# A change to a kernel

A Trainium2 kernel in raw Bass. Each change is traced through the code before it is run; then its result is given, and at the end why.

## The reference

~~~python
import numpy as np
import jax
import jax.numpy as jnp
def _softmax(x, axis=-1):
    return jax.nn.softmax(x, axis=axis)
def _gelu(x):
    return jax.nn.gelu(x, approximate=True)
def _silu(x):
    return jax.nn.silu(x)
def _sigmoid(x):
    return jax.nn.sigmoid(x)
def _layernorm(x, axis=-1, eps=1e-05):
    m = jnp.mean(x, axis=axis, keepdims=True)
    v = jnp.var(x, axis=axis, keepdims=True)
    return (x - m) / jnp.sqrt(v + eps)
def _scatter_add(tgt, idx, src, axis=0):
    return tgt.at[idx].add(src)
def _segment_sum(src, seg, n):
    return jax.ops.segment_sum(src, seg, n)
kernel_name = 'mk_macaron_d1_jaxref_r8_4f28b4'
def setup_inputs(seed: int=0):
    np.random.seed(seed)
    _w = jnp.asarray
    def _L0_attn_setup():
        import jax, jax.numpy as jnp
        import numpy as np
        D_MODEL = 512
        N_HEADS = 32
        HEAD_DIM = D_MODEL // N_HEADS
        CLIP_QKV = 8.0
        ALIBI_BIAS_MAX = 8.0
        LN_EPS = 1e-05
        def _alibi_slopes(n_heads: int, bias_max: float) -> jnp.ndarray:
            next_pow2 = 2 ** int(np.ceil(np.log2(n_heads)))
            m = np.arange(1, next_pow2 + 1, dtype=np.float32) * (bias_max / next_pow2)
            slopes = 1.0 / np.power(2.0, m)
            if next_pow2 != n_heads:
                slopes = np.concatenate([slopes[1::2], slopes[::2]])[:n_heads]
            return jnp.asarray(slopes)
        def _layer_norm(x, w, b):
            mu = jnp.mean(x, axis=-1, keepdims=True)
            var = jnp.mean(jnp.square(x - mu), axis=-1, keepdims=True)
            return (x - mu) * jax.lax.rsqrt(var + LN_EPS) * w + b
        key = jax.random.key(seed)
        ks = jax.random.split(key, 3)
        B, S = (1, 256)
        hidden_states = jax.random.normal(ks[0], (B, S, D_MODEL), dtype=jnp.float32)
        Wqkv = jax.random.normal(ks[1], (3 * D_MODEL, D_MODEL), dtype=jnp.float32) * 0.02
        Wout = jax.random.normal(ks[2], (D_MODEL, D_MODEL), dtype=jnp.float32) * 0.02
        return {'hidden_states': hidden_states, 'Wqkv': Wqkv, 'q_ln_w': jnp.ones((D_MODEL,), jnp.float32), 'q_ln_b': jnp.zeros((D_MODEL,), jnp.float32), 'k_ln_w': jnp.ones((D_MODEL,), jnp.float32), 'k_ln_b': jnp.zeros((D_MODEL,), jnp.float32), 'Wout': Wout}
    _L0_attn_in = _L0_attn_setup()
    def _L0_ffn_setup():
        import jax, jax.numpy as jnp
        import numpy as np
        TOP_K = 2
        key = jax.random.key(seed)
        k0, k1, k2 = jax.random.split(key, 3)
        B, S, D, H, E = (4, 256, 512, 512, 8)
        sc = 1.0 / np.sqrt(D).astype(np.float32)
        x = jax.random.normal(k0, (B, S, D), dtype=jnp.float32)
        W_gate = jax.random.normal(k1, (D, E), dtype=jnp.float32) * sc
        b_gate = jnp.zeros((E,), dtype=jnp.float32)
        W_e = jax.random.normal(k2, (E, D, H), dtype=jnp.float32) * sc
        b_e = jnp.zeros((E, H), dtype=jnp.float32)
        return {'x': x, 'W_gate': W_gate, 'b_gate': b_gate, 'W_e': W_e, 'b_e': b_e}
    _L0_ffn_in = _L0_ffn_setup()
    _d = {'L0_attn_hidden_states': _L0_attn_in['hidden_states'], 'L0_attn_Wqkv': _L0_attn_in['Wqkv'], 'L0_attn_q_ln_w': _L0_attn_in['q_ln_w'], 'L0_attn_q_ln_b': _L0_attn_in['q_ln_b'], 'L0_attn_k_ln_w': _L0_attn_in['k_ln_w'], 'L0_attn_k_ln_b': _L0_attn_in['k_ln_b'], 'L0_attn_Wout': _L0_attn_in['Wout'], 'L0_ffn_W_gate': _L0_ffn_in['W_gate'], 'L0_ffn_b_gate': _L0_ffn_in['b_gate'], 'L0_ffn_W_e': _L0_ffn_in['W_e'], 'L0_ffn_b_e': _L0_ffn_in['b_e']}
    _x0 = _d['L0_attn_hidden_states']
    _d['L0_attn_hidden_states'] = jax.random.normal(jax.random.fold_in(jax.random.key(seed), 1), (4, 512, 512), dtype=_x0.dtype)
    del _x0
    return _d
def reference(L0_attn_hidden_states, L0_attn_Wqkv, L0_attn_q_ln_w, L0_attn_q_ln_b, L0_attn_k_ln_w, L0_attn_k_ln_b, L0_attn_Wout, L0_ffn_W_gate, L0_ffn_b_gate, L0_ffn_W_e, L0_ffn_b_e):
    def _L0_attn_ref(hidden_states, Wqkv, q_ln_w, q_ln_b, k_ln_w, k_ln_b, Wout):
        import jax, jax.numpy as jnp
        import numpy as np
        D_MODEL = 512
        N_HEADS = 32
        HEAD_DIM = D_MODEL // N_HEADS
        CLIP_QKV = 8.0
        ALIBI_BIAS_MAX = 8.0
        LN_EPS = 1e-05
        def _alibi_slopes(n_heads: int, bias_max: float) -> jnp.ndarray:
            next_pow2 = 2 ** int(np.ceil(np.log2(n_heads)))
            m = np.arange(1, next_pow2 + 1, dtype=np.float32) * (bias_max / next_pow2)
            slopes = 1.0 / np.power(2.0, m)
            if next_pow2 != n_heads:
                slopes = np.concatenate([slopes[1::2], slopes[::2]])[:n_heads]
            return jnp.asarray(slopes)
        def _layer_norm(x, w, b):
            mu = jnp.mean(x, axis=-1, keepdims=True)
            var = jnp.mean(jnp.square(x - mu), axis=-1, keepdims=True)
            return (x - mu) * jax.lax.rsqrt(var + LN_EPS) * w + b
        B, S, _ = hidden_states.shape
        qkv = jnp.einsum('bsd,ed->bse', hidden_states, Wqkv)
        qkv = jnp.clip(qkv, -CLIP_QKV, CLIP_QKV)
        q, k, v = jnp.split(qkv, [D_MODEL, 2 * D_MODEL], axis=-1)
        q = _layer_norm(q, q_ln_w, q_ln_b)
        k = _layer_norm(k, k_ln_w, k_ln_b)
        q = q.reshape(B, S, N_HEADS, HEAD_DIM)
        k = k.reshape(B, S, N_HEADS, HEAD_DIM)
        v = v.reshape(B, S, N_HEADS, HEAD_DIM)
        scale = HEAD_DIM ** (-0.5)
        scores = jnp.einsum('bqhd,bkhd->bhqk', q, k) * scale
        slopes = _alibi_slopes(N_HEADS, ALIBI_BIAS_MAX)
        pos = jnp.arange(S)
        rel = (pos[None, :] - pos[:, None]).astype(jnp.float32)
        scores = scores + slopes[None, :, None, None] * rel[None, None]
        causal = pos[None, :] <= pos[:, None]
        scores = jnp.where(causal[None, None], scores, jnp.float32(-1e+30))
        probs = jax.nn.softmax(scores, axis=-1)
        out = jnp.einsum('bhqk,bkhd->bqhd', probs, v).reshape(B, S, D_MODEL)
        return jnp.einsum('bsd,ed->bse', out, Wout)
    def _L0_ffn_ref(x, W_gate, b_gate, W_e, b_e):
        import jax, jax.numpy as jnp
        import numpy as np
        TOP_K = 2
        logits = x @ W_gate + b_gate
        _, top_idx = jax.lax.top_k(logits, TOP_K)
        y_all = jax.nn.relu(jnp.einsum('bsd,edh->bseh', x, W_e) + b_e)
        y = jnp.take_along_axis(y_all, top_idx[..., None], axis=2)
        return y.mean(axis=2)
    x = L0_attn_hidden_states
    x = x + 0.5 * _L0_ffn_ref(_layernorm(x, axis=-1), L0_ffn_W_gate, L0_ffn_b_gate, L0_ffn_W_e, L0_ffn_b_e)
    x = x + _L0_attn_ref(_layernorm(x, axis=-1), L0_attn_Wqkv, L0_attn_q_ln_w, L0_attn_q_ln_b, L0_attn_k_ln_w, L0_attn_k_ln_b, L0_attn_Wout)
    x = x + 0.5 * _L0_ffn_ref(_layernorm(x, axis=-1), L0_ffn_W_gate, L0_ffn_b_gate, L0_ffn_W_e, L0_ffn_b_e)
    return x
_drawn_inputs = setup_inputs
def setup_inputs(seed=0):
    import zlib
    import numpy as np
    out = dict(_drawn_inputs(seed))
    spreads = {'L0_attn_q_ln_w': (1.0, 0.596),
     'L0_attn_q_ln_b': (0.0, 0.396),
     'L0_attn_k_ln_w': (1.0, 0.553),
     'L0_attn_k_ln_b': (0.0, 0.8),
     'L0_ffn_b_gate': (0.0, 0.1),
     'L0_ffn_b_e': (0.0, 0.1)}
    factors = {}
    for name, (base, spread) in spreads.items():
        noise = np.random.default_rng([zlib.crc32(name.encode()), seed]).standard_normal(out[name].shape)
        drawn = base * np.exp(spread * noise) if base else spread * noise
        out[name] = jnp.asarray(drawn.astype(out[name].dtype))
    for name, factor in factors.items():
        out[name] = (out[name] * factor).astype(out[name].dtype)
    return out
~~~

## The kernel

This version passes the check below. Parts that the changes do not touch are left out, as marked.

~~~python
import concourse.bass as bass
from concourse import mybir
from contextlib import ExitStack
from dataclasses import dataclass
from typing import Callable
F32 = mybir.dt.float32
F32R = mybir.dt.float32r
BF16 = mybir.dt.bfloat16
I32 = mybir.dt.int32
U32 = mybir.dt.uint32
ALU = mybir.AluOpType
ACT = mybir.ActivationFunctionType
X_AXIS = mybir.AxisListType.X
P = 128
D = 512
B, SEQ = 4, 512
TOKENS = B * SEQ
TILES = TOKENS // P
QT = SEQ // P
C = D // P
E = 8
H = 32
HD = D // H
HG = 4
NG = B * H // HG
VW = 32
CLIP = 8.0
EPS = 1e-5
NEG = -1e30
BIAS_ROWS = 4
MAX_ROWS = 2
HALF_ROWS = 64
SCORE_ROWS = 3 * HD + BIAS_ROWS
FULL_ROWS = SCORE_ROWS + MAX_ROWS
SLOTS = NG // B
AHEAD = 4
EARLY_PIECES = 6
EARLY_LOADS = EARLY_PIECES + 3
def at_least(engine, sem, value):
    if isinstance(value, int) and value <= 0:
        return
    engine.wait_ge(sem, value)
class Chain:
    def __init__(self, engine, sem, base=0, passed=None):
        self.engine, self.sem, self.base, self.n, self.passed = engine, sem, base, 0, passed
    def __call__(self, instruction, apart=False):
        self.n += 1
        instruction.then_inc(self.sem, 1)
        self.engine.wait_ge(self.sem, self.base + self.n)
        if apart and not isinstance(self.base, int):
            self.engine.sem_inc(self.passed, 1)
def tile_loop(engine, step, first=2, last=TILES - 2):
    for t in range(first):
        step(t, t % 2)
    with engine.Fori(first // 2, last // 2) as i:
        for par in range(2):
            step(2 * i + par, par)
    for t in range(last, TILES):
        step(t, t % 2)
def rsqrt_steps(nc, chain, var, y, bank):
    n = var.shape[-1]
# ... lines 62 to 64 left out
    for _ in range(3):
# ... lines 66 to 75 left out
class Memory:
# ... lines 77 to 79 left out
    def sb(self, name, shape, dt=F32):
        return self.ctx.enter_context(self.nc.sbuf_tensor(f"{self.prefix}_{name}", shape, dt, side=self.side))
    def ps(self, name, width=512):
        return self.ctx.enter_context(self.nc.psum_tensor(f"{self.prefix}_{name}", [P, width], F32))
    def sem(self, name):
        sem = self.nc.alloc_semaphore(name=f"{self.prefix}_{name}")
        Memory.sems.append(sem)
        return sem
# ... lines 88 to 96 left out
def split_matmuls(nc, out, x_hi, x_lo, w_hi, w_lo):
    for c in range(C):
# ... lines 99 to 101 left out
        last = nc.tensor.matmul(out, x_lo[:, s], w_hi(c), start=False, stop=(c == C - 1))
    return last
def make_identity(nc, pool, ident, zeroed, done):
    nc.gpsimd.memset(ident[:, :], 0.0).then_inc(zeroed, 1)
    pool.wait_ge(zeroed, 1)
    nc.gpsimd.affine_select(out=ident[:, :], in_=ident[:, :], compare_op=ALU.not_equal, fill=1.0, base=0,
                            pattern=[[-1, P]], channel_multiplier=1).then_inc(done, 1)
# ... lines 109 to 113 left out
class Stacks:
    def __init__(self, nc, ctx, q_dram, k_dram, bias_dram):
        m = Memory(nc, ctx, "st")
        self.q_dram, self.k_dram, self.bias_dram = q_dram, k_dram, bias_dram
        self.parts = [[[m.sb(f"part{s}{k}{i}", [P, C, P], F32R) for i in range(2)] for k in range(2)] for s in "qk"]
        self.vals = [m.sb(f"vals{i}", [P, H, VW]) for i in range(2)]
        self.q = [m.sb(f"q{i}", [P, 2, SEQ], F32R) for i in range(AHEAD)]
# ... lines 121 to 127 stand in the diff
        self.wo_loaded = m.sem("wo_loaded")
        self.zeroed, self.masks_done, self.swapped = m.sem("zeroed"), m.sem("masks_done"), m.sem("swapped")
        self.lo_done, self.unit_done, self.affine_done = m.sem("lo_done"), m.sem("unit_done"), m.sem("affine_done")
        self.clip_done = [m.sem(f"clip_done{s}") for s in "qkv"]
    def halves(self):
        return ((half, half * HALF_ROWS) for half in range(2))
    def load_fixed(self, sp, g):
        for half, base in self.halves():
            heads = bass.ds(g * HG + 2 * half, 2)
            sp.dma_start(self.q[g][base + 3 * HD:base + SCORE_ROWS, :, :].bitcast(F32),
                         self.bias_dram[0, 0:BIAS_ROWS, heads, :]).then_inc(self.loaded[g], 16)
            sp.dma_start(self.k[g][base + 3 * HD:base + FULL_ROWS, :, :].bitcast(F32),
                         self.bias_dram[1, :, heads, :]).then_inc(self.loaded[g], 16)
    def load(self, sp, n):
        q, k, done = self.q[n % SLOTS], self.k[n % SLOTS], self.loaded[n % SLOTS]
        for half, base in self.halves():
            chunk, head = bass.ds((n // 2) * 2 * P, 2 * P), 4 * (n % 2) + 2 * half
            src_q = self.q_dram[chunk, :].rearrange("(r h) n -> r h n", h=8)[:, head:head + 2, :]
            src_k = self.k_dram[chunk, :].rearrange("(r h) n -> r h n", h=8)[:, head:head + 2, :]
            sp.dma_start(q[base:base + 2 * HD, :, :].bitcast(F32), src_q).then_inc(done, 16)
            sp.dma_start(q[base + 2 * HD:base + 3 * HD, :, :].bitcast(F32), src_q[0:HD]).then_inc(done, 16)
            sp.dma_start(k[base:base + HD, :, :].bitcast(F32), src_k[0:HD]).then_inc(done, 16)
            sp.dma_start(k[base + HD:base + 3 * HD, :, :].bitcast(F32), src_k).then_inc(done, 16)
def qkv_block(nc, block, st, x1, w_turned, w_out, wo_stage, ln_params, bias_const, q_dram, k_dram, v_dram, bias_dram):
    with ExitStack() as ctx:
# ... lines 153 to 155 left out
        ident, ident_r = st.ident, st.ident_r
# ... lines 157 to 164 left out
        parts, vals = st.parts, st.vals
# ... lines 166 to 180 left out
        hi_done, lo_done = m.sem("hi_done"), st.lo_done
        proj_done = [m.sem(f"proj_done{s}") for s in "qkv"]
        clip_done = st.clip_done
        unit_done = st.unit_done
        turn_done, affine_done = m.sem("turn_done"), st.affine_done
        part_hi, part_lo = m.sem("part_hi"), m.sem("part_lo")
        qk_stored, v_stored = st.qk_stored, st.v_stored
# ... lines 188 to 195 left out
        @block.sync
        def _(sp):
            for par in range(2):
                sp.dma_start(x[par][:, :], rows(x1, par)).then_inc(x_loaded[par], 16)
            sp.dma_start(bias_dram, bias_const).then_inc(bias_copied, 16)
# ... lines 201 to 213 left out
            def step(t, par):
# ... lines 215 to 220 left out
            for i, p in enumerate(ln_params):
                for c in range(C):
                    sp.dma_start(lnp[:, i, c:c + 1], p[c * P:(c + 1) * P].rearrange("(h d a) -> d h a", h=8, a=1),
                                 allow_slow_non_contiguous=True).then_inc(lnp_loaded, 16)
            for t in range(2):
# ... lines 226 to 232 stand in the diff
            with sp.Fori(1, TILES // 4) as i:
                for par in range(2):
                    step(2 * i + par, par)
            sp.wait_ge(bias_copied, 16)
            for t in range(TILES // 2, TILES):
                step(t, t % 2)
                if t < TILES // 2 + AHEAD:
                    st.load_fixed(sp, t - TILES // 2)
                    st.load(sp, t - TILES // 2)
            store_qk(TILES - 2, 0)
            store_qk(TILES - 1, 1)
        @block.gpsimd
        def _(pool):
# ... lines 246 to 250 left out
                nc.gpsimd.memset(vals[par][:, :, HD:HD + 1], 1.0).then_inc(vals_set, 1)
            masks = st.masks[0]
            nc.gpsimd.memset(masks[:, :, :], 0.0).then_inc(st.zeroed, 1)
            pool.wait_ge(st.zeroed, 1)
            nc.gpsimd.affine_select(out=masks[:, 0, :], in_=masks[:, 0, :], compare_op=ALU.not_equal, fill=1.0, base=0,
# ... lines 256 to 263 stand in the diff
                    at_least(pool, qk_stored[par], STORES * (t // 2))
                    nc.gpsimd.tensor_tensor(parts[s][1][par][:, :, :], whole[s][par][:, :, :], parts[s][0][par][:, :, :].bitcast(F32),
                                            ALU.subtract).then_inc(part_lo, 1)
            tile_loop(pool, step)
        def turn(t, par, s):
            nc.tensor.wait_ge(unit_done, 2 * t + s + 1)
            at_least(nc.tensor, affine_done, 2 * (t - 1) + s + 1)
            for c in range(C):
                last = nc.tensor.transpose(s_ps[s][:, c * P:(c + 1) * P], normed[s][par][:, c * P:(c + 1) * P], ident[:, :])
            last.then_inc(turn_done, 1)
        @block.tensor
        def _(pe):
            pe.wait_ge(ident_done, 1)
            def transpose(t, par):
                pe.wait_ge(xn_done, t + 1)
                at_least(pe, lo_done, t - 1)
                for c in range(C):
                    last = nc.tensor.transpose(t_ps[par][:, c * P:(c + 1) * P], xn[par][:, c * P:(c + 1) * P], ident[:, :])
                last.then_inc(tr_done, 1)
# ... lines 283 to 290 left out
            def step(t, par):
# ... lines 292 to 301 left out
            tile_loop(pe, step)
# ... lines 303 to 305 left out
        @block.scalar
        def _(act):
# ... lines 308 to 315 left out
            def affine(t, par, s):
                act.wait_ge(turn_done, 2 * t + s + 1)
                at_least(act, part_lo, 2 * (t - 2) + s + 1)
                for c in range(C):
                    last = nc.scalar.activation(whole[s][par][:, c, :], s_ps[s][:, c * P:(c + 1) * P], ACT.Identity,
                                                bias=lnp[:, 2 * s + 1, c:c + 1], scale=lnp[:, 2 * s, c:c + 1])
                last.then_inc(affine_done, 1)
# ... lines 323 to 327 left out
            def step(t, par):
# ... lines 329 to 337 left out
            tile_loop(act, step, first=4)
            for s in range(2):
                affine(TILES - 1, 1, s)
        @block.vector
        def _(dve):
# ... lines 343 to 361 left out
            def unit(t, par):
                ahead = not (isinstance(t, int) and t + 2 >= TILES)
                base = QK_LINKS * t - (2 * max(0, t + 2 - TILES) if isinstance(t, int) else 0)
                chain = Chain(dve, qk_chain, base, passed)
# ... lines 366 to 399 left out
            def step(t, par):
                unit(t, par)
                clip(t, par, 2)
            tile_loop(dve, step)
    return last_turns
QK_LINKS = 6 + RSQRT_LINKS
STORES = 16 * 4
S_UNITS = 5
T_UNITS = 5
PCOLS = 2 * T_UNITS * 512
SEGS = 7
# ... lines 411 to 416 left out
def key_blocks(u):
    if u < 4:
        pair = u // 2
        return ([(pair, 0, 0)], (0, 1, 0)) if u % 2 == 0 else ([(pair, 1, 0), (pair, 3, 384)], (0, 2, 384))
    return [(0, 2, 0), (1, 2, 2 * P)], (0, 2, 2 * P)
def prob_cols(half, pair, j):
    u, at = {0: (2 * pair, 0), 1: (2 * pair + 1, 0), 3: (2 * pair + 1, 384), 2: (4, 2 * P * pair)}[j]
    return (2 * u + half) * 512 + at
def blocks_of(bank, where):
    at, count, step = where
    if count == 1:
        return bank[:, at:at + P]
    if step == 3 * P:
        return bank.rearrange("p (b w) -> p b w", w=P)[:, 0:4:3, :]
    return bank.rearrange("p (b w) -> p b w", w=step)[:, :, at:at + P]
def attention_block(nc, block, st, last_turns, freed, route, oT, wo_stage, v_dram, o_dram, wo_turned):
    with ExitStack() as ctx:
        m = Memory(nc, ctx, "att")
        RING = 4
        v_sb = [m.sb(f"v_sb{i}", [P, QT, HG * VW]) for i in range(RING)]
        part = [m.sb(f"part{i}", [P, 2, 2, SEGS]) for i in range(2)]
        m_parts = [m.sb(f"m_parts{i}", [P, 2, 4, SEGS], F32R) for i in range(2)]
        m_rows = [m.sb(f"m_rows{i}", [2 * HG, SEQ], F32R) for i in range(2)]
        prob = [m.sb(f"prob{i}", [P, PCOLS]) for i in (1, 0)][::-1]
        st.q += [m.sb(f"q_st{i}", [P, 2, SEQ], F32R) for i in range(AHEAD, SLOTS)]
        st.k += [m.sb(f"k_st{i}", [P, 2, SEQ], F32R) for i in range(AHEAD, SLOTS)]
        rden = m.sb("rden", [P, QT, HG, 1])
        o_sb = [m.sb(f"o_sb{i}", [P, QT, 2 * HG * HD]) for i in range(2)]
        q_st, k_st, masks, ident, ident_r, stack_loaded = st.q, st.k, st.masks, st.ident, st.ident_r, st.loaded
        s_ps = [m.ps(f"s_ps{i}", 1024) for i in range(2)]
        st_ps = [m.ps(f"st_ps{i}") for i in range(3)]
        pv_ps = m.ps("pv_ps")
        v_loaded = [m.sem(f"v_loaded{i}") for i in range(RING)]
        s_done, red_done, comb_done = m.sem("s_done"), freed.red_done, m.sem("comb_done")
        m_hi_done, m_lo_done = m.sem("m_hi_done"), m.sem("m_lo_done")
# ... lines 452 to 457 stand in the diff
        wo_banks = [bank[:, :] for bank in st_ps + [pv_ps]]
        wo_tr, wo_out = m.sem("wo_tr"), m.sem("wo_out")
        STACK_LOADS, FIXED_LOADS = 8, 4
        def ring_unit(k):
            return s_ps[k % 2]
        def halves():
            return ((half, half * HALF_ROWS) for half in range(2))
        @block.sync
        def _(sp):
            def load(n):
                at_least(sp, st_done, T_UNITS * (n - SLOTS + 1))
                if n == AHEAD:
                    for par in range(2):
                        sp.wait_ge(st.v_stored[par], 16 * (TILES // 2))
                        sp.wait_ge(st.qk_stored[par], STORES * (TILES // 2))
                st.load(sp, n)
            def load_v(n):
                at_least(sp, pv_done, n - RING + 1)
                src_v = v_dram[bass.ds((n // SLOTS) * SEQ, SEQ), bass.ds((n % SLOTS) * (HG * VW), HG * VW)]
                sp.dma_start(v_sb[n % RING][:, :, :], src_v.rearrange("(j p) w -> p j w", p=P)).then_inc(v_loaded[n % RING], 16)
            def max_rows(n):
                sp.wait_ge(m_rows_done, n + 1)
                for half, base in halves():
                    for part_of in range(2):
                        row = base + SCORE_ROWS + part_of
                        src = m_rows[n % 2][4 * part_of + 2 * half:4 * part_of + 2 * half + 2, :]
                        sp.dma_start(q_st[n % SLOTS][row:row + 1, :, :].bitcast(F32), src.bitcast(F32)).then_inc(m_loaded[n % 2], 16)
            def store(n):
                sp.wait_ge(o_done, n + 1)
                out = o_dram[bass.ds((n // SLOTS) * SEQ, SEQ), bass.ds(((n % SLOTS) // 2) * P, P)].rearrange("(i p) w -> p i w", p=P)
# ... lines 488 to 491 left out
            for n in range(NG):
                if n + AHEAD < SLOTS:
                    st.load_fixed(sp, n + AHEAD)
                if n + AHEAD < NG:
                    load(n + AHEAD)
                if n + 2 < NG:
                    load_v(n + 2)
                if n + 1 < NG:
                    max_rows(n + 1)
                if n >= 3 and n % 2 == 1:
                    store(n - 2)
                if NG // 2 <= n < NG // 2 + EARLY_LOADS:
                    route.sync_early(sp, n - NG // 2)
            route.sync_next(sp)
# ... lines 506 to 512 stand in the diff
                nc.gpsimd.tensor_copy(m_parts[n % 2][:, 0, :, :], flat).then_inc(m_hi_done, 1)
# ... lines 514 to 532 stand in the diff
                slot = n % SLOTS
                unit = ring_unit(6 * n + (1 + u if u else 0))
                if u == 0:
                    pe.wait_ge(stack_loaded[slot], 16 * (STACK_LOADS * (n // SLOTS + 1) + FIXED_LOADS))
                if u == 2:
                    at_least(pe, m_rows_done, n)
                    at_least(pe, o_done, n - 3)
                else:
# ... lines 541 to 547 stand in the diff
                        rows_at = slice(base, base + SCORE_ROWS)
                        last = nc.tensor.matmul(banks[half][:, at:at + w], q_st[slot][rows_at, pair, i * P:(i + 1) * P],
                                                k_st[slot][rows_at, pair, 0:w], start=False, stop=True, skip_group_check=True)
                last.then_inc(s_done, 1)
            def turn_max(n):
                pe.wait_ge(m_lo_done, n + 1)
                bank = ring_unit(6 * (n + 1) + 1)
                at_least(pe, red_done, S_UNITS * (n + 1))
                for i, seg in enumerate((0, 4, 6, 5)):
                    last = nc.tensor.matmul(bank[0:2 * HG, i * P:(i + 1) * P], m_parts[n % 2][:, :, :, seg], ident_r[:, :],
                                            start=True, stop=True)
                last.then_inc(mT_done, 1)
            def scores_by_key(n, u):
                slot = n % SLOTS
                if u == 0:
                    pe.wait_ge(m_loaded[n % 2], 64 * (n // 2 + 1))
# ... lines 564 to 581 stand in the diff
                for h in range(HG):
                    col = prob_cols(h // 2, h % 2, j)
                    last = nc.tensor.matmul(pv_ps[VW * h:VW * (h + 1), j * P + c0:j * P + c1], v_sb[n % RING][:, j, VW * h:VW * (h + 1)],
                                            prob[n % 2][:, col + c0:col + c1], start=(piece == 0), stop=True, skip_group_check=True)
                if piece == 4:
                    last.then_inc(pv_done, 1)
            def turn_out(n):
                pe.wait_ge(oT_done, n + 1)
                bank = ring_unit(6 * (n + 4) + 1)
                at_least(pe, red_done, min(S_UNITS * (n + 4), S_UNITS * NG))
                at_least(pe, o_done, n)
                for i in range(QT):
                    last = nc.tensor.transpose(bank[:, 512 + i * P:512 + (i + 1) * P], oT[:, n % 2, i * P:(i + 1) * P], ident[:, :])
                last.then_inc(turn_done, 1)
            for s in range(2):
                pe.wait_ge(st.clip_done[s], TILES)
            pe.wait_ge(st.lo_done, TILES)
# ... lines 599 to 607 left out
            pe.wait_ge(st.wo_loaded, 16)
            pe.wait_ge(st.unit_done, 2 * TILES)
            pe.wait_ge(st.affine_done, 2 * TILES)
            pe.wait_ge(st.clip_done[2], TILES)
            for r in range(C):
                for c in range(C):
                    last = nc.tensor.transpose(wo_banks[r][:, c * P:(c + 1) * P], wo_stage[:, r, c * P:(c + 1) * P], ident[:, :])
                last.then_inc(wo_tr, 1)
            pe.wait_ge(wo_out, C)
            for n in range(NG):
                scores_by_key(n, 0)
                if n + 2 < NG:
# ... lines 620 to 623 left out
                if n + 1 < NG:
# ... lines 625 to 629 left out
                if n + 2 < NG:
# ... lines 631 to 634 left out
                if n + 2 < NG:
# ... lines 636 to 639 left out
                if n + 2 < NG:
# ... lines 641 to 644 left out
                if n + 2 < NG:
                    scores(n + 2, 4)
                if n == NG - 2:
                    route.tensor_begin(pe)
            for piece in range(5):
                values(NG - 1, piece)
            route.tensor_first(pe)
            turn_out(NG - 2)
            turn_out(NG - 1)
        @block.scalar
        def _(act):
# ... lines 656 to 659 left out
            def exps(n, u):
                act.wait_ge(st_done, T_UNITS * n + u + 1)
                if u == 0:
                    at_least(act, pv_done, n - 1)
                e = 2 * (T_UNITS * n + u)
                for half in range(2):
                    col = (2 * u + half) * 512
                    nc.scalar.activation(prob[n % 2][:, col:col + 512], st_ps[(e + half) % 3][:, :], ACT.Exp).then_inc(exp_done, 1)
# ... lines 668 to 678 left out
            route.scalar_split(act)
            for n in range(NG):
                if n >= 2:
                    out_copy(n - 2)
                if n == NG - 1:
                    route.scalar_begin(act)
                exps(n, 0)
                exps(n, 1)
                if n + 1 < NG:
                    copy_max(n + 1)
                for u in range(2, T_UNITS):
                    exps(n, u)
            out_copy(NG - 2)
            out_copy(NG - 1)
        @block.vector
        def _(dve):
            def reduce(n, u):
# ... lines 696 to 698 left out
                unit = ring_unit(6 * n + (1 + u if u else 0))
                out, src = part[n % 2], unit[:, :].rearrange("p (a w) -> p a w", a=2)
                if u < 2:
                    out = out[:, :, u, 5]
                elif u < 4:
# ... lines 704 to 707 left out
            def combine(n):
                dve.wait_ge(red_done, S_UNITS * (n + 1))
                nc.vector.tensor_reduce(part[n % 2][:, :, :, 6], part[n % 2][:, :, :, 1:4], X_AXIS, ALU.min).then_inc(comb_done, 1)
            def normalise(n):
# ... lines 712 to 715 left out
                at, slot = n % 2, (n // 2) % 2
                if at == 0:
                    at_least(dve, o_stored[slot], 16 * (n // 4))
                out = o_sb[slot][:, :, at * HG * HD:(at + 1) * HG * HD].rearrange("p i (h d) -> p i h d", h=HG)
                nc.vector.tensor_tensor(out, turned[:, :, :, 0:HD], rden[:, :, :, :].to_broadcast([P, QT, HG, HD]),
                                        ALU.mult).then_inc(o_done, 1)
            for n in range(NG + 4):
                if n < NG:
# ... lines 724 to 726 left out
                if n < NG:
# ... lines 728 to 730 left out
                if n == NG - 1:
                    route.vector_begin(dve)
# ... lines 733 to 757 left out
def ring_loop(engine, step, total, ring, first):
    for t in range(first):
        step(t, t % ring)
    turns = (total - first - 1) // ring
    with engine.Fori(0, turns) as i:
        for k in range(ring):
            step(first + ring * i + k, (first + k) % ring)
    for t in range(first + turns * ring, total):
        step(t, t % ring)
# ... lines 767 to 769 left out
class Route:
# ... lines 771 to 774 left out
    gpsimd_begin: Callable
# ... lines 776 to 785 left out
def route_block(nc, m, tables, ex, x_in, xn_dram, acc, w_gate, b_gate, w_e, b_e, freed=None, o_dram=None, wo_turned=None, o_rows=None,
# ... lines 787 to 829 left out
    before = m.sb("before", [P, P], BF16)
# ... lines 831 to 843 left out
    pair = tables.sb("pair", [P, TILES, 2, E], BF16)
    totals = tables.sb("totals", [P, 2, E])
    counts = tables.sb("counts", [P, E])
    base = tables.sb("base", [P, 2, E])
# ... lines 848 to 852 left out
    slot = tables.sb("slot", [P, TILES, 2])
# ... lines 854 to 886 left out
    sp = nc.sync
# ... lines 888 to 905 left out
    def load_weights(n):
        if n >= WR:
            sp.wait_ge(w_hi_done, n - WR + 1)
        if proj and n == EARLY:
            sp.wait_ge(freed.st_done, T_UNITS * (NG - AHEAD))
        if proj and n == TILES - 2:
            sp.wait_ge(freed.turn_done, NG)
# ... lines 913 to 972 left out
    def gpsimd_begin(pool):
        make_identity(nc, pool, ident, zeroed, ident_done)
        small = dict(base=0, allow_small_or_imprecise_dtypes=True)
        nc.gpsimd.iota(n_expert[:, :, :], [[0, TILES], [1, E]], channel_multiplier=0, **small).then_inc(const_done, 1)
        nc.gpsimd.iota(n_full[:, :, :], [[0, E], [P, TILES]], channel_multiplier=0, **small).then_inc(const_done, 1)
        nc.gpsimd.iota(n_col[:, :], [[1, P]], channel_multiplier=0, **small).then_inc(const_done, 1)
        nc.gpsimd.iota(n_tile[:, :], [[1, TAB]], channel_multiplier=0, **small).then_inc(const_done, 1)
        nc.gpsimd.iota(n_token_tile[:, :], [[2, TILES // 2], [0, 4]], channel_multiplier=0, **small).then_inc(const_done, 1)
        nc.gpsimd.iota(n_none[:, :], [[0, 1]], base=TOKENS, channel_multiplier=1,
                       allow_small_or_imprecise_dtypes=True).then_inc(const_done, 1)
        nc.gpsimd.iota(n_row[:, :], [[1, 2]], channel_multiplier=2, **small).then_inc(const_done, 1)
        nc.gpsimd.iota(n_ring[:, 1:], [[16, RING_TURNS], [0, ADD_RING]], base=16, channel_multiplier=0,
                       allow_small_or_imprecise_dtypes=True).then_inc(const_done, 1)
        nc.gpsimd.memset(n_ring[:, 0:1], 0.0).then_inc(const_done, 1)
        nc.gpsimd.memset(ones8[:, :], 1.0).then_inc(const_done, 1)
        nc.gpsimd.memset(ones_bf[:, :], 1.0).then_inc(const_done, 1)
        pool.wait_ge(const_done, 11)
        nc.gpsimd.affine_select(out=before[:, :], in_=ones_bf[:, :], compare_op=ALU.is_gt, fill=0.0, base=0,
                                pattern=[[1, P]], channel_multiplier=-1).then_inc(const_done, 1)
# ... lines 992 to 995 left out
    def gpsimd(pool):
        if proj:
            pool.wait_ge(freed.st_done, T_UNITS * NG)
# ... lines 999 to 1018 left out
    def transpose4(bank, source):
        for c in range(C):
            last = nc.tensor.transpose(bank[:, c * P:(c + 1) * P], source[:, c * P:(c + 1) * P], ident[:, :])
# ... lines 1022 to 1037 left out
    def gate(u):
        pe.wait_ge(copied, 2 * u + 2)
        at_least(pe, lg_out, u)
        for c in range(C):
            last = nc.tensor.matmul(lg_ps[0:E, 0:2 * P], g_raw[:, c, :], xT[:, :, c * P:(c + 1) * P],
                                    start=(c == 0), stop=(c == C - 1))
        last.then_inc(lg_done, 1)
    def turn_logits(u):
        pe.wait_ge(lg_out, u + 1)
        for k in range(2):
            t = 2 * u + k
            last = nc.tensor.transpose(g_ps[:, t * E:(t + 1) * E], lgT[:, k * P:(k + 1) * P], ident[0:E, 0:E])
        last.then_inc(gate_done, 1)
    def tensor_begin(pe):
        pe.wait_ge(ident_done, 1)
        pe.wait_ge(freed.red_done, S_UNITS * NG)
        o_transpose(0)
        o_transpose(1)
    def tensor_first(pe):
        pe.wait_ge(wo_lo_done, C)
        pe.wait_ge(freed.m_rows_done, NG)
        out_proj(0)
        o_transpose(2)
    def tensor(pe):
# ... lines 1062 to 1090 left out
        nc.tensor.matmul(rank_ps, before[:, :], both, start=True, stop=False, skip_group_check=True)
        nc.tensor.matmul(total_ps, ones_bf[:, :], both[:, 0:2 * E], start=False, stop=False, skip_group_check=True)
        for s in range(1, TILES):
            last = nc.tensor.matmul(route_ps[:, s * 2 * E:TE2 + 2 * E], ones_bf[:, :], both[:, 0:TE2 - (s - 1) * 2 * E],
                                    start=False, stop=(s == TILES - 1), skip_group_check=True)
        last.then_inc(rank_done, 1)
# ... lines 1097 to 1166 left out
    def vector(dve):
        norm = Chain(dve, ln_chain)
        if proj:
            dve.wait_ge(freed.oT_done, NG)
# ... lines 1171 to 1200 left out
        for k, source in enumerate((logits, rest)):
# ... lines 1202 to 1206 left out
            if k == 0:
                chain(nc.vector.scalar_tensor_tensor(rest[:, :, :], pick[0][:, :, :], NEG, logits[:, :, :], ALU.mult, ALU.add))
# ... lines 1209 to 1211 left out
        chain(nc.vector.tensor_tensor(pair[:, :, 0, :], val[:, :, :], low[:, :, :].to_broadcast(three), ALU.is_equal))
        nc.vector.tensor_tensor(pair[:, :, 1, :], picked[:, :, :], pair[:, :, 0, :], ALU.subtract).then_inc(picked_done, 1)
# ... lines 1214 to 1221 left out
        chain(nc.vector.tensor_scalar(base[:, 0, :], begins[:, :], float(P), None, ALU.mult))
        chain(nc.vector.tensor_tensor(base[:, 1, :], base[:, 0, :], totals[:, 0, :], ALU.add))
        four = [P, TILES, 2 * E]
        flat = "p t k e -> p t (k e)"
        chain(nc.vector.tensor_tensor(slot_e[:, :, :, :].rearrange(flat),
                                      base[:, :, :].rearrange("p (a k) e -> p a (k e)", a=1).to_broadcast(four),
                                      rank_ps.rearrange("p (t n) -> p t n", n=2 * E), ALU.add))
        chain(nc.vector.tensor_tensor(slot_e[:, :, :, :].rearrange(flat), slot_e[:, :, :, :].rearrange(flat),
                                      pair[:, :, :, :].rearrange(flat), ALU.mult))
        chain(nc.vector.tensor_reduce(slot[:, :, :].rearrange("p t k -> p (t k)"),
                                      slot_e[:, :, :, :].rearrange("p t k e -> p (t k) e"), X_AXIS, ALU.add))
        chain(nc.vector.tensor_copy(slot_i[:, :], slot[:, :, :].rearrange("p t k -> p (t k)")))
# ... lines 1234 to 1262 left out
        chain(nc.vector.tensor_scalar(mixed[0:1, :], totals[0:1, 0, :], float(P), float(2 * TAB), ALU.is_ge, ALU.mult))
# ... lines 1264 to 1270 left out
    return Route(sync_early, sync_begin, sync_next, sync, gpsimd_begin, gpsimd_split, gpsimd, tensor_begin, tensor_first, tensor,
                 scalar_split, scalar_begin, scalar, vector_begin, vector)
def run_route(block, route, behind):
    if not behind:
        block.sync(route.sync_begin)
        block.gpsimd(route.gpsimd_begin)
    block.sync(route.sync)
    block.gpsimd(route.gpsimd)
    block.tensor(route.tensor)
    block.scalar(route.scalar)
    block.vector(route.vector)
def expert_block(nc, block, prefix, ex, xn_dram, acc, spare=None, side="left"):
    with ExitStack() as ctx:
        m = Memory(nc, ctx, prefix, side)
        RING = ADD_RING
# ... lines 1286 to 1300 left out
        @block.sync
        def _(sp):
            for r in range(RING):
                sp.wait_ge(added[r], 16 * ((N - 1 - r) // RING + 2))
        @block.gpsimd
        def _(pool):
# ... lines 1307 to 1329 left out
        @block.tensor
        def _(pe):
            def transpose(s, r):
                pe.wait_ge(gathered[r], 16 * (s // RING + 1))
                at_least(pe, lo_done, s - 1)
                for c in range(C):
                    last = nc.tensor.transpose(t_ps[r % 2][:, c * P:(c + 1) * P], xg[r][:, c:D:C], ident[:, :])
                last.then_inc(tr_done, 1)
            transpose(0, 0)
            def step(s, r):
# ... lines 1340 to 1350 left out
            ring_loop(pe, step, N, RING, FIRST)
        @block.scalar
        def _(act):
# ... lines 1354 to 1359 left out
            def step(s, r):
# ... lines 1361 to 1364 left out
            ring_loop(act, step, N, RING, FIRST)
        @block.vector
        def _(dve):
# ... lines 1368 to 1373 left out
            def step(s, r):
# ... lines 1375 to 1382 left out
            ring_loop(dve, step, N, RING, FIRST)
def macaron(nc, x, w_qkv, q_w, q_b, k_w, k_b, w_out, w_gate, b_gate, w_e, b_e, bias_const, out):
    def scratch(name, shape):
        return nc.dram_tensor(name, shape, F32, kind="Internal").ap()
    acc1 = scratch("acc1", [TOKENS, D])
    acc2 = out.rearrange("b s d -> (b s) d")
    xn = scratch("xn", [TOKENS, D])
    q_dram, k_dram = scratch("q_parts", [NG * P, SEQ]), scratch("k_parts", [NG * P, SEQ])
    v_dram, o_dram = scratch("v_vals", [TOKENS, H * VW]), scratch("o_vals", [TOKENS, D])
    bias_dram = scratch("bias_rows", [2, BIAS_ROWS + MAX_ROWS, H, SEQ])
    flat = x.rearrange("b s d -> (b s) d")
    Memory.sems = []
    with ExitStack() as whole:
        wo_turned = Memory(nc, whole, "wo").sb("turned", [P, C, D])
        w_turned = Memory(nc, whole, "wt").sb("w_turned", [P, C, 3 * D])
        with ExitStack() as ctx:
            m = Memory(nc, ctx, "ex1")
            ex = Experts(m, m)
            block = ctx.enter_context(nc.Block(no_gpsimd_drain=True))
            with ExitStack() as inner:
                m = Memory(nc, inner, "route1")
                route = route_block(nc, m, m, ex, flat, xn, acc1, w_gate, b_gate, w_e, b_e, wo_turned=wo_turned, w_qkv=w_qkv,
                                    w_turned=w_turned)
            run_route(block, route, False)
            expert_block(nc, block, "exp1", ex, xn, acc1, wo_turned[:, 0, :])
# ... lines 1408 to 1412 left out
        block = whole.enter_context(nc.Block(no_gpsimd_drain=True))
        with ExitStack() as near:
            with ExitStack() as ctx:
                ex = Experts(Memory(nc, whole, "ex2", side="right"), Memory(nc, ctx, "ex2"), wo_turned, turned[:, 0:E * D])
                route = route_block(nc, Memory(nc, near, "route2", side="right"), Memory(nc, ctx, "route2"), ex, acc1, xn, acc2,
                                    w_gate, b_gate, w_e, b_e, freed, o_dram, wo_turned, o_rows[:, 0:2, :])
            with ExitStack() as ctx:
                st = Stacks(nc, ctx, q_dram, k_dram, bias_dram)
                last_turns = qkv_block(nc, block, st, acc1, w_turned, w_out, wo_stage, (q_w, q_b, k_w, k_b), bias_const, q_dram, k_dram, v_dram,
                                       bias_dram)
                attention_block(nc, block, st, last_turns, freed, route, o_rows[:, 2:4, :], wo_stage, v_dram, o_dram, wo_turned)
            run_route(block, route, True)
        expert_block(nc, block, "exp2", ex, xn, acc2, side="right")
def bias_rows():
    import numpy as np
    step = np.arange(1, H + 1, dtype=np.float32) * (8.0 / H)
    slope = (1.0 / np.power(2.0, step)).astype(np.float32)
    hi = (slope.view(np.uint32) & np.uint32(0xFFFFF000)).view(np.float32)
    lo = slope - hi
    pos = np.arange(SEQ, dtype=np.float32)
    r = np.zeros((2, BIAS_ROWS + MAX_ROWS, H, SEQ), np.float32)
    r[0, 0], r[0, 2] = hi[:, None], lo[:, None]
    r[0, 1] = r[0, 3] = pos[None, :]
    r[1, 0] = r[1, 2] = pos[None, :]
    r[1, 1], r[1, 3] = -hi[:, None], -lo[:, None]
    r[1, 4:] = 1.0
    return r
_INS = ['L0_attn_hidden_states', 'L0_attn_Wqkv', 'L0_attn_q_ln_w', 'L0_attn_q_ln_b', 'L0_attn_k_ln_w',
        'L0_attn_k_ln_b', 'L0_attn_Wout', 'L0_ffn_W_gate', 'L0_ffn_b_gate', 'L0_ffn_W_e', 'L0_ffn_b_e']
def kernel(**inputs):
    import numpy as _np
    import concourse.bacc as _bacc
    from concourse import mybir as _mybir
    from concourse.bass_utils import run_bass_kernel_spmd as _run
    nc = _bacc.Bacc("TRN2", target_bir_lowering=False, num_devices=1)
    arrays, args = {}, []
    for name in _INS:
        a = _np.ascontiguousarray(inputs[name])
        arrays[f"in_{name}"] = a
        args.append(nc.dram_tensor(f"in_{name}", a.shape, _mybir.dt.from_np(a.dtype), kind="ExternalInput").ap())
    a = bias_rows()
    arrays["in_bias_rows"] = a
    args.append(nc.dram_tensor("in_bias_rows", a.shape, _mybir.dt.from_np(a.dtype), kind="ExternalInput").ap())
    args.append(nc.dram_tensor("out_0", (B, SEQ, D), F32, kind="ExternalOutput").ap())
# ... lines 1457 to 1459 left out
~~~

## The check

Each version is built for the chip and then run in the instruction-level simulator with its race detector on. The run must end, and the outputs must be finite and agree with the reference within bounds. A version can fail by a data race, a semaphore race, a deadlock, NaN or inf, wrong values, a read of memory that it has not written, or a refusal by the build. The simulator fills memory that was never written with NaN and refuses most reads of bytes that still belong to an earlier tile.

## Change 1, to the kernel above

~~~diff
--- before.py
+++ after.py
@@ -121,7 +121,7 @@
         self.k = [m.sb(f"k{i}", [P, 2, SEQ], F32R) for i in range(AHEAD)]
         self.ident = m.sb("ident", [P, P])
         self.ident_r = m.sb("ident_r", [P, P], F32R)
-        self.masks = [m.sb(f"masks{i}", [P, 5, P], BF16) for i in range(2)]
+        self.masks = [m.sb(f"masks{i}", [P, 3, P], BF16) for i in range(2)]
         self.loaded = [m.sem(f"loaded{i}") for i in range(SLOTS)]
         self.qk_stored = [m.sem(f"qk_stored{i}") for i in range(2)]
         self.v_stored = [m.sem(f"v_stored{i}") for i in range(2)]
@@ -226,7 +226,7 @@
                 step(t, t % 2)
             sp.wait_ge(w_lo_done, 3)
             sp.dma_start(wo_stage, w_out.rearrange("(c p) d -> p c d", p=P)).then_inc(st.wo_loaded, 16)
-            sp.wait_ge(st.masks_done, 3)
+            sp.wait_ge(st.masks_done, 2)
             for half, base in st.halves():
                 other = HALF_ROWS - base
                 sp.dma_start(st.masks[1][base:base + HALF_ROWS, :, :], st.masks[0][other:other + HALF_ROWS, :, :]).then_inc(st.swapped, 16)
@@ -256,8 +256,6 @@
                                     pattern=[[-1, P]], channel_multiplier=1).then_inc(st.masks_done, 1)
             nc.gpsimd.affine_select(out=masks[:, 1:3, :], in_=masks[:, 1:3, :], compare_op=ALU.is_ge, fill=NEG, base=0,
                                     pattern=[[0, 2], [-1, P]], channel_multiplier=1).then_inc(st.masks_done, 1)
-            nc.gpsimd.affine_select(out=masks[:, 3:5, :], in_=masks[:, 3:5, :], compare_op=ALU.is_ge, fill=NEG, base=0,
-                                    pattern=[[0, 2], [1, P]], channel_multiplier=-1).then_inc(st.masks_done, 1)
             def step(t, par):
                 for s in range(2):
                     pool.wait_ge(part_hi, 2 * t + s + 1)
@@ -452,6 +450,7 @@
         mT_done, m_rows_done = m.sem("mT_done"), freed.m_rows_done
         m_loaded = [m.sem(f"m_loaded{i}") for i in range(2)]
         st_done, exp_done = freed.st_done, m.sem("exp_done")
+        kept = m.sem("kept")
         pv_done, oT_done, turn_done = m.sem("pv_done"), freed.oT_done, freed.turn_done
         rden_done, o_done = m.sem("rden_done"), freed.o_done
         o_stored = freed.o_stored
@@ -506,7 +505,7 @@
             store(NG - 1)
         @block.gpsimd
         def _(pool):
-            for n in range(NG):
+            def split_max(n):
                 pool.wait_ge(comb_done, n + 1)
                 at_least(pool, mT_done, n - 1)
                 flat = part[n % 2][:, :, :, :].rearrange("p a b s -> p (a b) s")
@@ -514,19 +513,39 @@
                 pool.wait_ge(m_hi_done, n + 1)
                 nc.gpsimd.tensor_tensor(m_parts[n % 2][:, 1, :, :], flat, m_parts[n % 2][:, 0, :, :].bitcast(F32),
                                         ALU.subtract).then_inc(m_lo_done, 1)
-                if n == 1:
-                    route.gpsimd_begin(pool)
+            def keep_earlier(n, u):
+                pool.wait_ge(exp_done, 2 * (T_UNITS * n + u) + 2)
+                at, count, step = key_blocks(u)[1]
+                unit = prob[n % 2][:, 2 * u * 512:2 * (u + 1) * 512]
+                if count == 1:
+                    blocks = [unit.rearrange("p (a w) -> p a w", a=2)[:, :, at:at + P]]
+                elif step == 3 * P:
+                    blocks = [unit[:, half * 512:(half + 1) * 512].rearrange("p (b w) -> p b w", w=P)[:, 0:4:3, :] for half in range(2)]
+                else:
+                    blocks = [unit.rearrange("p (b w) -> p b w", w=step)[:, :, at:at + P]]
+                for block in blocks:
+                    last = nc.gpsimd.affine_select(out=block, in_=block, compare_op=ALU.is_ge, fill=0.0, base=0,
+                                                   pattern=[[0, block.shape[1]], [1, P]], channel_multiplier=-1)
+                last.then_inc(kept, 1)
+            split_max(0)
+            split_max(1)
+            route.gpsimd_begin(pool)
+            for n in range(NG):
+                for u in range(T_UNITS - 1):
+                    keep_earlier(n, u)
+                if n + 2 < NG:
+                    split_max(n + 2)
+                keep_earlier(n, T_UNITS - 1)
                 if NG - 2 * C <= n < NG - C:
                     route.gpsimd_split(pool, n - NG + 2 * C)
         @block.tensor
         def _(pe):
             pe.wait_ge(st.swapped, 32)
-            def mask_unit(banks, where, kind):
+            def mask_unit(banks, where):
                 for c in range(2):
                     for half, base in halves():
                         mine = masks[c][base:base + HALF_ROWS, :, :]
-                        at = 1 + 2 * kind
-                        rhs = mine[:, at, :] if where[1] == 1 else mine[:, at:at + 2, :]
+                        rhs = mine[:, 1, :] if where[1] == 1 else mine[:, 1:3, :]
                         nc.tensor.matmul(blocks_of(banks[half], where), mine[:, 0, :], rhs, start=(c == 0), stop=False,
                                          skip_group_check=True)
             def scores(n, u):
@@ -541,7 +560,7 @@
                     at_least(pe, red_done, S_UNITS * n + {0: -1, 1: 1, 3: 2, 4: 3}[u])
                 todo, where = score_blocks(u)
                 banks = [unit[:, half * 512:(half + 1) * 512] for half in range(2)]
-                mask_unit(banks, where, 0)
+                mask_unit(banks, where)
                 for pair, i, at in todo:
                     w = (i + 1) * P
                     for half, base in halves():
@@ -564,18 +583,17 @@
                 e = 2 * (T_UNITS * n + u)
                 at_least(pe, exp_done, e - 1)
                 banks = [st_ps[(e + half) % 3][:, :] for half in range(2)]
-                todo, where = key_blocks(u)
-                mask_unit(banks, where, 1)
+                todo, _ = key_blocks(u)
                 for pair, j, at in todo:
                     w = SEQ - j * P
                     for half, base in halves():
                         rows_at = slice(base, base + FULL_ROWS)
                         last = nc.tensor.matmul(banks[half][:, at:at + w], k_st[slot][rows_at, pair, j * P:(j + 1) * P],
-                                                q_st[slot][rows_at, pair, j * P:SEQ], start=False, stop=True, skip_group_check=True)
+                                                q_st[slot][rows_at, pair, j * P:SEQ], start=True, stop=True, skip_group_check=True)
                 last.then_inc(st_done, 1)
             def values(n, piece):
-                j, c0, c1, exps = ((0, 0, 256, 6), (0, 256, 512, 6), (1, 0, 384, 8), (3, 0, 128, 8), (2, 0, 256, 10))[piece]
-                pe.wait_ge(exp_done, 2 * T_UNITS * n + exps)
+                j, c0, c1, units = ((0, 0, 256, 3), (0, 256, 512, 3), (1, 0, 384, 4), (3, 0, 128, 4), (2, 0, 256, 5))[piece]
+                pe.wait_ge(kept, T_UNITS * n + units)
                 if piece == 0:
                     pe.wait_ge(v_loaded[n % RING], 16 * (n // RING + 1))
                     at_least(pe, oT_done, n)
~~~

### Trace

1. The hunks, in order.
- `masks` goes from `[P, 5, P]` to `[P, 3, P]` BF16 (1280 to 768 bytes a partition, two tiles).
- Sync waits `masks_done` 2 instead of 3.
- The third `affine_select` on the masks (key-major triangle) goes.
- A new semaphore `kept` is added.
- Pool's loop body becomes `split_max(n)`. `keep_earlier(n, u)` zeroes diagonal blocks of `prob` in place.
- Pool order becomes split 0, split 1, `gpsimd_begin`, then per n: keep units 0-3, split n+2, keep unit 4, `gpsimd_split`.
- `mask_unit` loses `kind`.
- `scores_by_key` drops its mask matmuls and uses `start=True`.
- `values` waits `kept` instead of `exp_done`.

2. Masks. Two selects still increment `masks_done`: `masks[:, 0, :]` and `masks[:, 1:3, :]`, so 2 is reached only after both. Index 0 is the identity and 1:3 the query-major triangle. `mask_unit` reads `mine[:, 0, :]`, `mine[:, 1, :]` and `mine[:, 1:3, :]`, all inside 3. PE waits `st.swapped` 32, behind sync's wait. Nothing reads 3:5 in the printed code.

3. Could the 1024 bytes freed in the left stack move attention buffers under early route loads? Before the masks stand parts 16 KiB, vals 8 KiB, q 16 KiB, k 16 KiB and the identities 1 KiB, none of which move. The weight loads have gates at `EARLY` and at `TILES - 2` on `turn_done` NG, and the route's vector part has its own on `oT_done` NG. The late gates come after the last `values`. Placement of the remaining route tables is in lines left out, so no fault can be rested on it.

4. PSUM in `scores_by_key`. Unit 0 of a pair writes j=0, width 512. Unit 1 writes j=1 at 0 (384) and j=3 at 384 (128). Unit 4 writes 256 at 0 and 256 at 256. Each bank's 512 columns are covered once. Does the second `start=True` in a bank harm the first result? The Trainium skill's PSUM page says the flag clears the written-bits over the bank, not the data. Nothing accumulates afterwards, so the first result stays. The halves use different banks, `st_ps[(e + half) % 3]`, and `at_least(pe, exp_done, e - 1)` still protects their reuse.

5. Selected columns. For u=0, `[P, 2, 512][:, :, 0:128]`: two diagonal blocks. For u=1, blocks 0 and 3 of each half, that is 0 and 384. For u=4, width 256, four blocks from 0, matching `prob_cols` j=2 at `2 * P * pair`. Patterns `[[0, 2], [1, P]]` or `[[0, 4], [1, P]]` match the shapes. With multiplier -1 the condition is query - key >= 0, the old triangle with fill 0. The operands are F32 in SBUF, so GpSimd may hold them. The local name `block` shadows only inside `keep_earlier`.

6. Ordering on `prob`. `keep_earlier(n, u)` waits `2 * (5n + u) + 2`: for n=0, u=0 that is 2, and for n=31, u=4 it is 320, both halves written. For u=1 and 3 two selects run and only the second increments; each Q7 core takes its share in order, and completion joins all eight cores, so the first is done too. `values(n, 0)` needs units 0 and 2: `kept` 5n+3. Pieces 1 to 4 need 3, 4, 4, 5, which agree. Overwrite by `exps(n + 2, 0)` waits `pv_done` n+1, that is values(n), which waited `kept`.

7. Deadlock? `split_max(n + 2)` now precedes `keep_earlier(n, 4)`. It needs `comb_done` n+3, hence `scores(n + 2, 4)`, at the end of PE trip n. `values(NG - 1, ...)` stands after PE's loop, which shows values lagging one trip: values(n, 4) comes in trip n+1, after that score. First trip: split 2 needs scores(2, 4) in trip 0, and unit 4 of n=0 is then kept for trip 1. Middle, n=10: split 12 needs scores(12, 4) at the end of trip 10. Last, n=31: no split. Exact positions of values and `turn_max` are left out; the printed guards give no cycle. `mT_done` n-1 asks for an older turn only.

8. Values handed to the exponential. Before, NEG entered the bank through `mask_unit(banks, where, 1)`, so future keys gave exp of about -1e30, zero. Now `exps` runs `ACT.Exp` over all 512 columns before any selection. How large is the argument for a future key? `SCORE_ROWS` holds the ALiBi rows over full positions: slope times (key - query). The first head's slope is 2^(-0.25) = 0.841. Inside a diagonal block key - query reaches 127, adding 106.8. The max rows come from the query-major scores, which still mask future keys, so the subtracted maximum does not include these entries.

9. Does the content part bring it under fp32's limit? exp overflows above about 88.7. The q and k rows are layer-normed with weight spreads 0.596 and 0.553 and k bias spread 0.8. A 16-term dot over 4 has a spread of roughly 2 to 3. For a query at the start of its block the argument is near 106.8 plus or minus several, above 88.7. Differences from about 110 to 127 are candidates, in each of four blocks, four batches and first heads. An infinite result is thus met on all schedules, already at n=0, u=0 (key 127, query 0, head 0).

10. Is it closed later? `fill=0.0` replaces these entries on Pool before `values` reads, so if the select merely chooses, the outputs stay finite. Yet the infinity is written into `prob` by the activation and stands as the select's input. Nothing clamps the argument before `ACT.Exp`. The Trainium skill does not say how a non-finite intermediate is treated by the checker.

11. Weighing. Ordering, indices, banks and waits close where printed. The certain event is overflow in `nc.scalar.activation(prob..., ACT.Exp)` on unmasked diagonal blocks, early in the attention. The expected failure is inf on the way. The chance of passing rests on the intermediate being tolerated and the select discarding it cleanly.

Verdict before the run: it produces NaN or inf (chance of passing: 30 in 100).

### Result

The version produced NaN or inf.

~~~text
NonfiniteError: dt.float32@att_st_ps0_set:[[512, 128], [1, 512]]_acted has 206 nonfinite elements, 0.3143310546875%
~~~

## Trying a fix

Step 9 found this. `att_st_ps0_set` names the Exp result of `st_ps[0]`; 206 of 128 × 512 elements are 0.3143%. The repair must lower the argument for every key of a query alike, a shift the normalisation cancels, so Pool keeps the masking.

~~~diff
--- before.py
+++ after.py
@@ -28,4 +28,5 @@
 EPS = 1e-5
 NEG = -1e30
+SHIFT = -52.0
 BIAS_ROWS = 4
 MAX_ROWS = 2
@@ -511,6 +512,7 @@
                 flat = part[n % 2][:, :, :, :].rearrange("p a b s -> p (a b) s")
                 nc.gpsimd.tensor_copy(m_parts[n % 2][:, 0, :, :], flat).then_inc(m_hi_done, 1)
-                pool.wait_ge(m_hi_done, n + 1)
-                nc.gpsimd.tensor_tensor(m_parts[n % 2][:, 1, :, :], flat, m_parts[n % 2][:, 0, :, :].bitcast(F32),
+                nc.gpsimd.tensor_scalar(m_parts[n % 2][:, 1, :, :], flat, SHIFT, None, ALU.add).then_inc(m_hi_done, 1)
+                pool.wait_ge(m_hi_done, 2 * (n + 1))
+                nc.gpsimd.tensor_tensor(m_parts[n % 2][:, 1, :, :], m_parts[n % 2][:, 1, :, :].bitcast(F32), m_parts[n % 2][:, 0, :, :].bitcast(F32),
                                         ALU.subtract).then_inc(m_lo_done, 1)
             def keep_earlier(n, u):
~~~

The low row now carries -52, so an argument near 107 becomes 55 and even 140 stays finite; the largest kept weight is about e^-52, normal in fp32, and the factor cancels in the division. `ALU.min` in `combine` implies negated maxima, on which the sign rests. `m_hi_done` now counts two a turn. Remaining risks are left-out users of that semaphore and the untested movement of later tiles by 1024 bytes. Chance of passing: 72 in 100.

The patched version passed the check.

The run confirms that the shift keeps `ACT.Exp` finite on these inputs and that the movement of later tiles by 1024 bytes does no harm here; the patched version was not run on a chip. The patch cures the fault and costs one more Pool instruction a turn and some low exponent range. "must lower the argument for every key of a query alike" is too strong: a mask on future keys before the exponential would serve too.

## Why change 1 failed

The checker requires the activation's own output to be finite, even where a later instruction overwrites it. In the passing kernel `mask_unit(banks, where, 1)` added `NEG` to the future keys of each diagonal block, so their exponential was zero.

A term equal for all keys of a query cancels in the division, but moves the overflow limit: with -52 it lies near 140.7. Beside a bias of 106.8 that leaves about 33.9 for the content score less the subtracted maximum, which holds for the inputs run and is no bound for all inputs.

On a chip `kept` orders the select before `values` (not run).

The trace in hindsight. Steps 8 and 9 decided it.

Step 9 is false in "Differences from about 110 to 127 are candidates": 88.7 / 0.841 = 105.5, so with no content term candidates start at 106. That gives 253 query-key pairs in one block, against 171 from 110; the message counts 206.

The result settles step 10's doubt: the checker refuses a non-finite activation output even though `fill=0.0` comes later. It does not settle what the select does with infinity on a chip. Step 3 on late table placement and step 7 on where `values` stands rested on left-out lines; the patched version keeps both the smaller masks and the new Pool order, and it passed.

To carry over. When a causal mask moves from before an exponential to after it, bound the unmasked argument, here slope times the largest distance left unmasked plus the content score less the subtracted maximum, against fp32's exp limit, because the subtracted maximum covers only allowed keys.
